# Loop order and accumulation flags of the spectral mode-mixing matmuls in the tower

A Trainium2 kernel in raw Bass, reviewed for correctness before it was run.

## The reference

~~~python
import numpy as np
import jax
import jax.numpy as jnp
def _softmax(x, axis=-1):
    return jax.nn.softmax(x, axis=axis)
def _gelu(x):
    return jax.nn.gelu(x, approximate=True)
def _silu(x):
    return jax.nn.silu(x)
def _sigmoid(x):
    return jax.nn.sigmoid(x)
def _layernorm(x, axis=-1, eps=1e-05):
    m = jnp.mean(x, axis=axis, keepdims=True)
    v = jnp.var(x, axis=axis, keepdims=True)
    return (x - m) / jnp.sqrt(v + eps)
def _scatter_add(tgt, idx, src, axis=0):
    return tgt.at[idx].add(src)
def _segment_sum(src, seg, n):
    return jax.ops.segment_sum(src, seg, n)
kernel_name = 'mk_vit_tower_d1_tok_img256_r4_409429'
def setup_inputs(seed: int=0):
    np.random.seed(seed)
    _w = jnp.asarray
    def _rec_inputs():
        import jax
        import jax.numpy as jnp
        _rk = jax.random.key(seed)
        x = -0.000596345 + 1.00056 * jax.random.normal(jax.random.fold_in(_rk, 1), (32, 64, 64, 3), jnp.float32)
        return x
    x = _rec_inputs()
    def _L0_tok_setup():
        import jax, jax.numpy as jnp
        import numpy as np
        from jax import lax
        NEG_SLOPE = 0.01
        def leaky(v):
            return jnp.where(v >= 0, v, NEG_SLOPE * v)
        key = jax.random.key(seed)
        ks = jax.random.split(key, 12)
        B, H, W = (16, 64, 64)
        width, mx, my, L, nl = (32, 16, 16, 3, 4)
        scale = 1.0 / (width * width)
        return {'x': jax.random.normal(ks[0], (B, H, W, 3), jnp.float32), 'input_grid': jax.random.uniform(ks[1], (H, W, 2), jnp.float32), 'P_w': jax.random.normal(ks[2], (5, width), jnp.float32) * 0.3, 'P_b': jax.random.normal(ks[3], (width,), jnp.float32) * 0.05, 'spec_wr': jax.random.uniform(ks[4], (nl, width, width, mx, my), jnp.float32) * scale, 'spec_wi': jax.random.uniform(ks[5], (nl, width, width, mx, my), jnp.float32) * scale, 'conv_w': jax.random.normal(ks[6], (nl, width, width, L, L), jnp.float32) * 0.05, 'conv_b': jax.random.normal(ks[7], (nl, width), jnp.float32) * 0.05, 'Q1_w': jax.random.normal(ks[8], (width, width), jnp.float32) * 0.15, 'Q1_b': jax.random.normal(ks[9], (width,), jnp.float32) * 0.05, 'Q2_w': jax.random.normal(ks[10], (width, 1), jnp.float32) * 0.15, 'Q2_b': jax.random.normal(ks[11], (1,), jnp.float32) * 0.05}
    _L0_tok_all = _L0_tok_setup()
    _L0_tok_in = {k: v for k, v in _L0_tok_all.items() if k in ('input_grid', 'P_w', 'P_b', 'spec_wr', 'spec_wi', 'conv_w', 'conv_b', 'Q1_w', 'Q1_b', 'Q2_w', 'Q2_b')}
    del _L0_tok_all
    def _L0_attn_setup():
        import jax, jax.numpy as jnp
        import numpy as np
        key = jax.random.key(seed)
        k1, k2 = jax.random.split(key)
        B, N, F = (4, 1024, 64)
        nodes = jax.random.normal(k1, (B, N, F), dtype=jnp.float32)
        limit = np.sqrt(6.0 / (F + F)).astype(np.float32)
        W = jax.random.uniform(k2, (F, F), dtype=jnp.float32, minval=-limit, maxval=limit)
        return {'nodes': nodes, 'W': W}
    _L0_attn_all = _L0_attn_setup()
    _L0_attn_in = {k: v for k, v in _L0_attn_all.items() if k in ('W',)}
    del _L0_attn_all
    def _L0_ffn_setup():
        import jax, jax.numpy as jnp
        import numpy as np
        B, S, H, NH, NE = (4, 256, 64, 4, 4)
        D = H // NH
        EPS = 1e-08
        def layernorm(x, g, b):
            m = jnp.mean(x, axis=-1, keepdims=True)
            v = jnp.mean((x - m) ** 2, axis=-1, keepdims=True)
            return (x - m) / jnp.sqrt(v + EPS) * g + b
        key = jax.random.key(seed)
        ks = jax.random.split(key, 18)
        sc = 0.05
        return {'x': jax.random.normal(ks[0], (B, S, H), jnp.float32), 'hl_w': jax.random.normal(ks[1], (NH, D, H), jnp.float32) * sc, 'hl_b': jax.random.normal(ks[2], (NH, D), jnp.float32) * sc, 'wq': jax.random.normal(ks[3], (NH, NE, D, D), jnp.float32) * sc, 'wk': jax.random.normal(ks[4], (NH, D, D), jnp.float32) * sc, 'wv': jax.random.normal(ks[5], (NH, D, D), jnp.float32) * sc, 'gate_w': jax.random.normal(ks[6], (NH, NE, NE * D), jnp.float32) * sc, 'gate_b': jax.random.normal(ks[7], (NH, NE), jnp.float32) * sc, 'ln_g': jnp.ones((D,), jnp.float32), 'ln_b': jnp.zeros((D,), jnp.float32), 'fc1_w': jax.random.normal(ks[8], (D, D), jnp.float32) * sc, 'fc1_b': jax.random.normal(ks[9], (D,), jnp.float32) * sc, 'fc2_w': jax.random.normal(ks[10], (D, D), jnp.float32) * sc, 'fc2_b': jax.random.normal(ks[11], (D,), jnp.float32) * sc, 'fnorm_g': jnp.ones((D,), jnp.float32), 'fnorm_b': jnp.zeros((D,), jnp.float32), 'fgate_w': jax.random.normal(ks[12], (NH, H), jnp.float32) * sc}
    _L0_ffn_all = _L0_ffn_setup()
    _L0_ffn_in = {k: v for k, v in _L0_ffn_all.items() if k in ('hl_w', 'hl_b', 'wq', 'wk', 'wv', 'gate_w', 'gate_b', 'ln_g', 'ln_b', 'fc1_w', 'fc1_b', 'fc2_w', 'fc2_b', 'fnorm_g', 'fnorm_b', 'fgate_w')}
    del _L0_ffn_all
    return {'x': x, 'L0_tok_input_grid': _L0_tok_in['input_grid'], 'L0_tok_P_w': _L0_tok_in['P_w'], 'L0_tok_P_b': _L0_tok_in['P_b'], 'L0_tok_spec_wr': _L0_tok_in['spec_wr'], 'L0_tok_spec_wi': _L0_tok_in['spec_wi'], 'L0_tok_conv_w': _L0_tok_in['conv_w'], 'L0_tok_conv_b': _L0_tok_in['conv_b'], 'L0_tok_Q1_w': _L0_tok_in['Q1_w'], 'L0_tok_Q1_b': _L0_tok_in['Q1_b'], 'L0_tok_Q2_w': _L0_tok_in['Q2_w'], 'L0_tok_Q2_b': _L0_tok_in['Q2_b'], 'L0_attn_W': _L0_attn_in['W'], 'L0_ffn_hl_w': _L0_ffn_in['hl_w'], 'L0_ffn_hl_b': _L0_ffn_in['hl_b'], 'L0_ffn_wq': _L0_ffn_in['wq'], 'L0_ffn_wk': _L0_ffn_in['wk'], 'L0_ffn_wv': _L0_ffn_in['wv'], 'L0_ffn_gate_w': _L0_ffn_in['gate_w'], 'L0_ffn_gate_b': _L0_ffn_in['gate_b'], 'L0_ffn_ln_g': _L0_ffn_in['ln_g'], 'L0_ffn_ln_b': _L0_ffn_in['ln_b'], 'L0_ffn_fc1_w': _L0_ffn_in['fc1_w'], 'L0_ffn_fc1_b': _L0_ffn_in['fc1_b'], 'L0_ffn_fc2_w': _L0_ffn_in['fc2_w'], 'L0_ffn_fc2_b': _L0_ffn_in['fc2_b'], 'L0_ffn_fnorm_g': _L0_ffn_in['fnorm_g'], 'L0_ffn_fnorm_b': _L0_ffn_in['fnorm_b'], 'L0_ffn_fgate_w': _L0_ffn_in['fgate_w']}
def reference(x, L0_tok_input_grid, L0_tok_P_w, L0_tok_P_b, L0_tok_spec_wr, L0_tok_spec_wi, L0_tok_conv_w, L0_tok_conv_b, L0_tok_Q1_w, L0_tok_Q1_b, L0_tok_Q2_w, L0_tok_Q2_b, L0_attn_W, L0_ffn_hl_w, L0_ffn_hl_b, L0_ffn_wq, L0_ffn_wk, L0_ffn_wv, L0_ffn_gate_w, L0_ffn_gate_b, L0_ffn_ln_g, L0_ffn_ln_b, L0_ffn_fc1_w, L0_ffn_fc1_b, L0_ffn_fc2_w, L0_ffn_fc2_b, L0_ffn_fnorm_g, L0_ffn_fnorm_b, L0_ffn_fgate_w):
    import jax
    import jax.numpy as jnp
    def _L0_tok_ref(x, input_grid, P_w, P_b, spec_wr, spec_wi, conv_w, conv_b, Q1_w, Q1_b, Q2_w, Q2_b):
        import jax, jax.numpy as jnp
        import numpy as np
        from jax import lax
        NEG_SLOPE = 0.01
        def leaky(v):
            return jnp.where(v >= 0, v, NEG_SLOPE * v)
        B, H, W, _ = x.shape
        nl, _, _, mx, my = spec_wr.shape
        grid = jnp.broadcast_to(input_grid[None], (B, H, W, input_grid.shape[-1]))
        h = jnp.concatenate([grid, x], axis=-1) @ P_w + P_b
        h = jnp.transpose(h, (0, 3, 1, 2))
        dn = ('NCHW', 'OIHW', 'NCHW')
        for i in range(nl):
            h_ft = jnp.fft.rfft2(h)
            w_c = spec_wr[i] + 1j * spec_wi[i]
            out_modes = jnp.einsum('bixy,ioxy->boxy', h_ft[:, :, :mx, :my], w_c)
            spec = jnp.fft.irfft2(out_modes, s=(H, W))
            conv = lax.conv_general_dilated(h, conv_w[i], (1, 1), 'SAME', dimension_numbers=dn)
            conv = conv + conv_b[i][None, :, None, None]
            h = leaky(spec + conv)
        h = jnp.transpose(h, (0, 2, 3, 1))
        h = leaky(h @ Q1_w + Q1_b)
        out = (h @ Q2_w + Q2_b)[..., 0]
        return out
    def _L0_attn_ref(nodes, W):
        import jax, jax.numpy as jnp
        import numpy as np
        F = nodes.shape[-1]
        norm_const = 1.0 / jnp.sqrt(jnp.asarray(F, dtype=nodes.dtype))
        x = jnp.einsum('bnf,fg->bng', nodes, W)
        prods = jnp.einsum('bnf,bmf->bnm', x, nodes)
        att_scores = jax.nn.softmax(prods * norm_const, axis=-1)
        messgs = jnp.einsum('bnm,bmf->bnf', att_scores, nodes)
        return messgs
    def _L0_ffn_ref(x, hl_w, hl_b, wq, wk, wv, gate_w, gate_b, ln_g, ln_b, fc1_w, fc1_b, fc2_w, fc2_b, fnorm_g, fnorm_b, fgate_w):
        import jax, jax.numpy as jnp
        import numpy as np
        B, S, H, NH, NE = (4, 256, 64, 4, 4)
        D = H // NH
        EPS = 1e-08
        def layernorm(x, g, b):
            m = jnp.mean(x, axis=-1, keepdims=True)
            v = jnp.mean((x - m) ** 2, axis=-1, keepdims=True)
            return (x - m) / jnp.sqrt(v + EPS) * g + b
        b, s, h = x.shape
        nh, d, _ = wk.shape
        ne = wq.shape[1]
        sx = jnp.einsum('bsh,ndh->bnsd', x, hl_w) + hl_b[None, :, None, :]
        pad = sx == 0
        q = jnp.einsum('bnsd,neod->bneso', sx, wq)
        k = jnp.einsum('bnsd,nod->bnso', sx, wk)
        v = jnp.einsum('bnsd,nod->bnso', sx, wv)
        causal = jnp.where(jnp.tril(jnp.ones((s, s), bool)), 0.0, -jnp.inf).astype(x.dtype)
        scores = jnp.einsum('bnesd,bntd->bnest', q, k) * d ** 0.5 + causal
        att = jax.nn.softmax(scores, axis=-1)
        qkv = jnp.einsum('bnest,bntd->bnesd', att, v)
        qkv = jnp.where(pad[:, :, None], 0.0, qkv)
        out = jnp.transpose(qkv, (0, 1, 3, 2, 4)).reshape(b, nh, s, ne * d)
        gs = jax.nn.softmax(jnp.einsum('bnsf,nef->bnse', out, gate_w) + gate_b[None, :, None, :], axis=-1)
        mixed = jnp.einsum('bnsed,bnse->bnsd', out.reshape(b, nh, s, ne, d), gs)
        resid = sx[jnp.arange(nh), jnp.arange(nh)]
        hn = layernorm(mixed + resid, ln_g, ln_b)
        f_n = jnp.transpose(hn, (0, 2, 1, 3)).reshape(b, s, h)
        fx = f_n.reshape(b, s, nh, d)
        pm = fx == 0
        hx = jnp.where(pm, 0.0, fx @ fc1_w.T + fc1_b)
        hx = jax.nn.relu(hx)
        hx = jnp.where(pm, 0.0, hx @ fc2_w.T + fc2_b)
        hx = layernorm(hx + fx, fnorm_g, fnorm_b)
        fout = hx.reshape(b, s, h)
        fg = jax.nn.softmax(fout @ fgate_w.T, axis=-1)
        return (fout.reshape(b, s, nh, d) * fg[..., None]).reshape(b, s, h)
    h = _L0_tok_ref(x, L0_tok_input_grid, L0_tok_P_w, L0_tok_P_b, L0_tok_spec_wr, L0_tok_spec_wi, L0_tok_conv_w, L0_tok_conv_b, L0_tok_Q1_w, L0_tok_Q1_b, L0_tok_Q2_w, L0_tok_Q2_b)
    h = h + _L0_attn_ref(_layernorm(h, axis=-1), L0_attn_W)
    h = h + _L0_ffn_ref(_layernorm(h, axis=-1), L0_ffn_hl_w, L0_ffn_hl_b, L0_ffn_wq, L0_ffn_wk, L0_ffn_wv, L0_ffn_gate_w, L0_ffn_gate_b, L0_ffn_ln_g, L0_ffn_ln_b, L0_ffn_fc1_w, L0_ffn_fc1_b, L0_ffn_fc2_w, L0_ffn_fc2_b, L0_ffn_fnorm_g, L0_ffn_fnorm_b, L0_ffn_fgate_w)
    return h
_drawn_inputs = setup_inputs
def setup_inputs(seed=0):
    import zlib
    import numpy as np
    out = dict(_drawn_inputs(seed))
    spreads = {'L0_ffn_ln_g': (1.0, 0.2),
     'L0_ffn_ln_b': (0.0, 0.1),
     'L0_ffn_fnorm_g': (1.0, 0.2),
     'L0_ffn_fnorm_b': (0.0, 0.1)}
    factors = {'L0_tok_spec_wr': 8.0,
     'L0_tok_spec_wi': 8.0,
     'L0_ffn_wq': 8.0,
     'L0_ffn_wk': 8.0,
     'L0_ffn_gate_w': 38.296,
     'L0_ffn_gate_b': 27.52,
     'L0_ffn_fc1_w': 3.335,
     'L0_ffn_fc1_b': 8.0}
    for name, (base, spread) in spreads.items():
        noise = np.random.default_rng([zlib.crc32(name.encode()), seed]).standard_normal(out[name].shape)
        drawn = base * np.exp(spread * noise) if base else spread * noise
        out[name] = jnp.asarray(drawn.astype(out[name].dtype))
    for name, factor in factors.items():
        out[name] = (out[name] * factor).astype(out[name].dtype)
    return out
~~~

## The kernel before

This version passed the check below.

Parts that the change does not touch are left out, as marked.

~~~python
from contextlib import ExitStack
import numpy as np
import concourse.bass as bass
from concourse import mybir
F32 = mybir.dt.float32
F32R = mybir.dt.float32r
ALU = mybir.AluOpType
ACT = mybir.ActivationFunctionType
AX = mybir.AxisListType
ds = bass.ds
B, H, W = 32, 64, 64
C = 32
NL = 4
MODES = 16
G = 32
PITCH = G + 1
ROW = 2 * PITCH
AREA = PITCH * ROW
PAIRS = B // 2
HALF = G * G // 2
XIN = 20
def dft_constants():
# ... lines 23 to 60 left out
def build(nc, xin_d, pw_d, pb_d, dft_d, spec_d, conv_d, convb_d, q1w_d, q1b_d, q2w_d, q2b_d, tail_d, onehot_d, causal_d, out_d):
    x_d = nc.dram_tensor("activations", [PAIRS, 128, G * ROW], F32, kind="Internal").ap()
    h_d = nc.dram_tensor("tower_out", [PAIRS, 4, 2 * G * G], F32, kind="Internal").ap()
    build_tower(nc, xin_d, pw_d, pb_d, dft_d, spec_d, conv_d, convb_d, q1w_d, q1b_d, q2w_d, q2b_d, x_d, h_d)
    build_tail(nc, h_d, tail_d, onehot_d, causal_d, out_d)
def build_tower(nc, xin_d, pw_d, pb_d, dft_d, spec_d, conv_d, convb_d, q1w_d, q1b_d, q2w_d, q2b_d, x_d, h_d):
    with ExitStack() as ctx:
        def sb(name, shape, dt=F32):
            return ctx.enter_context(nc.sbuf_tensor(name, shape, dt))
        def sem(name):
            return ctx.enter_context(nc.semaphore(name))
# ... lines 72 to 106 left out
        psum = ctx.enter_context(nc.psum_tensor("psum", [128, 8, HALF], F32))
# ... lines 108 to 110 left out
        ap_ = psum[:, 6, 0:256]
        yp = psum[:, 7, :]
        zp = psum[:, :, :].rearrange("p a b -> p (a b)")
        s_const = sem("s_const")
        s_const2 = sem("s_const2")
        s_zero = sem("s_zero")
        s_past = sem("s_past")
        s_zhalo = sem("s_zhalo")
        s_zxin = sem("s_zxin")
        s_zspec = [sem("s_zspec0"), sem("s_zspec1")]
        s_xin = [sem("s_xin0"), sem("s_xin1")]
        s_pw = sem("s_pw")
        s_xhi = sem("s_xhi")
        s_xlo = sem("s_xlo")
        s_acc = sem("s_acc")
        s_bias = sem("s_bias")
        s_x = sem("s_x")
        s_store = [sem("s_store0"), sem("s_store1")]
        s_raw = sem("s_raw")
        s_hi = sem("s_hi")
        s_lo = sem("s_lo")
        s_xt = sem("s_xt")
        s_fx = sem("s_fx")
        s_ft = sem("s_ft")
        s_fy = sem("s_fy")
        s_spec = sem("s_spec")
        s_w = sem("s_w")
        s_neg = sem("s_neg")
        s_cw = sem("s_cw")
        s_cwhi = sem("s_cwhi")
        s_cwlo = sem("s_cwlo")
        s_mix = sem("s_mix")
        s_zt = sem("s_zt")
        s_v = sem("s_v")
        s_vt = sem("s_vt")
        s_h1 = sem("s_h1")
        s_h1b = sem("s_h1b")
        s_hid = sem("s_hid")
        s_y = sem("s_y")
        s_h = sem("s_h")
        s_hst = [sem("s_hst0"), sem("s_hst1")]
        block = ctx.enter_context(nc.Block())
        parts = [slice(0, AREA // 2), slice(AREA // 2, AREA)]
        def reached(eng, which, n):
            if not (isinstance(n, int) and n <= 0):
                eng.wait_ge(which, n)
        def over_pairs(eng, pair, after=None):
            pair(0, 0, True)
            pair(1, 1, False)
            with eng.Fori(1, PAIRS // 2) as it:
                pair(it * 2, 0, False)
                pair(it * 2 + 1, 1, False)
        def over_layers(eng, layer):
            with eng.Fori(0, NL - 1) as l:
                layer(l, False)
            layer(NL - 1, True)
        @block.sync
        def _(sp):
            for dst, src in ((pw[:], pw_d), (pb[:], pb_d), (dft[:], dft_d)):
                sp.dma_start(dst, src).then_inc(s_const, 16)
            sp.wait_ge(s_zxin, 2)
            def load_pair(p, k):
                for g in range(4):
                    sp.dma_start(xin[32 * g:32 * g + XIN, k], xin_d[:, ds(p * 2, 2), :]).then_inc(s_xin[k], 16)
            load_pair(0, 0)
            load_pair(1, 1)
            for dst, src in ((q1w[:], q1w_d), (q1b[:], q1b_d), (q2w[:], q2w_d), (q2b[:], q2b_d),
                             (conv_bias[:], convb_d)):
                sp.dma_start(dst, src).then_inc(s_const2, 16)
            sp.dma_start(wspec[:, :, 1:3, :], spec_d[0]).then_inc(s_w, 16)
            sp.dma_start(conv_stage[:], conv_d[0]).then_inc(s_cw, 16)
            with sp.Fori(1, PAIRS // 2) as it:
                for k in range(2):
                    sp.wait_ge(s_xhi, it * 2 + (k - 1))
                    sp.wait_ge(s_xlo, it * 2 + (k - 1))
                    load_pair(it * 2 + k, k)
            def load_halo(p):
                for s in range(2):
                    for r in range(2):
                        n = G * ROW - (s and r)
                        off = r * ROW + s
                        d = (1 - s) * 64 + (1 - r) * 32
                        g = s * 64 + r * 32
                        sp.dma_start(halo[d:d + 32, off:off + n],
                                     x_d[ds(p, 1), g:g + 32, 0:n].rearrange("a p n -> (a p) n")
                                     ).then_inc(s_raw, 16)
            def layer(l, last):
                for k in range(2):
                    sp.wait_ge(s_store[k], (l + 1) * (16 * PAIRS // 2))
                sp.sem_inc(s_past, 1)
                sp.wait_ge(s_acc, (l + 1) * (4 * PAIRS))
                sp.wait_ge(s_zhalo, 1)
                load_halo(0)
                if not last:
                    sp.wait_ge(s_mix, l + 1)
                    sp.dma_start(wspec[:, :, 1:3, :],
                                 spec_d[ds(l + 1, 1)].rearrange("a p n t o -> (a p) n t o")).then_inc(s_w, 16)
                    sp.wait_ge(s_cwlo, l + 1)
                    sp.wait_ge(s_cwhi, l + 1)
                    sp.dma_start(conv_stage[:],
                                 conv_d[ds(l + 1, 1)].rearrange("a p s n -> (a p) s n")).then_inc(s_cw, 16)
                with sp.Fori(1, PAIRS) as p:
                    sp.wait_ge(s_hi, l * B + p * 2)
                    sp.wait_ge(s_lo, l * B + p * 2)
                    load_halo(p)
            over_layers(sp, layer)
        @block.gpsimd
        def _(pool):
            nc.gpsimd.memset(xin[:, 0], 0.0).then_inc(s_zxin, 1)
            nc.gpsimd.memset(x_now[:, :, :, G:PITCH], 0.0).then_inc(s_zero, 1)
            nc.gpsimd.memset(halo[:], 0.0).then_inc(s_zhalo, 1)
            def store_pair(T, p, k):
                pool.wait_ge(s_x, T * 4 + 4)
                pool.dma_start(x_d[ds(p, 1)].rearrange("a p n -> (a p) n"),
                               x_now[:, k].rearrange("p i j -> p (i j)")).then_inc(s_store[k], 16)
            def negate(l):
                pool.wait_ge(s_w, (l + 1) * 16)
                pool.sem_inc(s_past, 1)
                nc.gpsimd.tensor_scalar(wspec[:, :, 0, :], wspec[:, :, 2, :], -1.0, None,
                                        ALU.mult).then_inc(s_neg, 1)
            def input_lo(p, k):
                pool.wait_ge(s_xhi, p + 1)
                reached(pool, s_xlo, p)
                nc.gpsimd.tensor_tensor(xin_part[k][64:128], xin[64:128, k], xin_part[k][64:128].bitcast(F32),
                                        ALU.subtract).then_inc(s_xlo, 1)
            pool.wait_ge(s_zhalo, 1)
            pool.wait_ge(s_zero, 1)
            input_lo(0, 0)
            input_lo(1, 1)
            pool.wait_ge(s_xlo, 2)
            nc.gpsimd.memset(spec[:, :, 0:MODES], 0.0).then_inc(s_zspec[0], 1)
            pool.wait_ge(s_zspec[0], 1)
            store_pair(0, 0, 0)
            with pool.Fori(1, PAIRS // 2) as it:
                for k in range(2):
                    input_lo(it * 2 + k, k)
                    store_pair(it * 2 + (k - 1), it * 2 + (k - 1), 1 - k)
            store_pair(PAIRS - 1, PAIRS - 1, 1)
            negate(0)
            with pool.Fori(0, NL - 1) as l:
                negate(l + 1)
                with pool.Fori(0, PAIRS // 2) as it:
                    for k in range(2):
                        store_pair(l * PAIRS + (it * 2 + (k + PAIRS)), it * 2 + k, k)
            with pool.Fori(0, PAIRS // 2) as it:
                for k in range(2):
                    pool.wait_ge(s_h, it * 2 + k + 1)
                    for u in range(4):
                        pool.dma_start(h_d[ds(it * 2 + k, 1), :, HALF * u:HALF * u + HALF]
                                       .rearrange("a p n -> (a p) n"),
                                       h_now[32 * u:32 * u + 4, k, :]).then_inc(s_hst[k], 16)
            for k in range(2):
                pool.wait_ge(s_hst[k], PAIRS // 2 * 4 * 16)
                pool.wait_ge(s_store[k], NL * PAIRS // 2 * 16)
        @block.tensor
        def _(pe):
            mm = nc.tensor.matmul
            def rows_forward(T, xt=xt):
                pe.wait_ge(s_xt, T * 2 + 2)
                reached(pe, s_ft, T)
                for h in range(2):
                    for m in range(2):
                        z = mm(fxp[64 * m:64 * m + 64, h, :], ex, xt[:, 32 * h + m:32 * h + 32:2, :],
                               start=True, stop=True)
                z.then_inc(s_fx, 1)
            def columns_forward(T):
                pe.wait_ge(s_ft, T + 1)
                reached(pe, s_spec, T)
                for kyb in range(4):
                    for ri in range(2):
                        for h in range(2):
                            k0 = ri * MODES + 4 * kyb + 2 * h
                            z = mm(ap_[64 * h:64 * h + 64, 64 * kyb:64 * kyb + 64],
                                   ft[:, k0:k0 + 2, :].rearrange("p a c -> p (a c)"), ey[:, ri, :],
                                   start=(ri == 0), stop=(ri == 1))
                z.then_inc(s_fy, 1)
            def project(T, k, first):
                pe.wait_ge(s_xlo, T + 1)
                for u in range(4):
                    if not (first and u < 2):
                        pe.wait_ge(s_x, T * 4 + (u - 1))
                    mm(acc[u % 2], pw_part[:], xin_part[k][:, :, 256 * u:256 * u + 256].rearrange("p m (i j) -> p i m j", j=G),
                       start=True, stop=True).then_inc(s_acc, 1)
                    if u == 1 and not (isinstance(T, int) and T < 2):
                        columns_forward(T - 2)
                if not first:
                    rows_forward(T - 1, (xt_odd, xt)[k])
            pe.wait_ge(s_const, 16 * 3)
            pe.wait_ge(s_pw, 2)
            over_pairs(pe, project)
            columns_forward(PAIRS - 2)
            rows_forward(PAIRS - 1, xt_odd)
            columns_forward(PAIRS - 1)
            pe.wait_ge(s_const2, 16 * 5)
            def mix(l):
                pe.wait_ge(s_spec, (l + 1) * PAIRS)
                pe.wait_ge(s_neg, l + 1)
                pe.wait_ge(s_x, (l + 1) * (4 * PAIRS))
                pe.sem_inc(s_past, 1)
                for kx in range(MODES):
                    for im in range(2):
                        col = (2 * kx + im) * 128
                        for ri in range(2):
                            for kyb in range(4):
                                z = mm(zp[32 * kyb:32 * kyb + 32, col:col + 128],
                                       wspec[:, kyb * MODES + kx, 1 + im - ri, :],
                                       spec[:, kyb, 2 * kx + ri].rearrange("p q b -> p (q b)"),
                                       start=(ri == 0), stop=(ri == 1))
                z.then_inc(s_mix, 1)
            def columns_back(l, p):
                for m in range(4):
                    z = mm(vp[:, 256 * m:256 * m + 256], iy[:, m, :],
                           zt[:, :, ds(p * 2, 2), :].rearrange("p k b o -> p k (b o)"), start=True, stop=True)
                z.then_inc(s_v, 1)
            def conv_units(l, p, k, units):
                T = l * PAIRS + p
                for u in units:
                    pe.wait_ge(s_x, T * 4 + (4 * PAIRS + u - 1))
                    if u == 0:
                        pe.wait_ge(s_hi, T * 2 + 2)
                        pe.wait_ge(s_lo, T * 2 + 2)
                    first = True
                    for wts, img in ((conv_hi, halo_hi), (conv_lo, halo_hi), (conv_hi, halo_lo)):
                        grid = img[:, k].rearrange("p (i j) -> p i j", j=PITCH)
                        for t in range(4):
                            di, dj = t // 2, t % 2
                            mm(acc[u % 2], wts[:, t, :], grid[:, 16 * u + 2 * di:16 * u + 2 * di + 16, dj:dj + G],
                               start=first, stop=False, skip_group_check=True)
                            first = False
                    if u == 0:
                        pe.wait_ge(s_vt, T + 1)
                    for ih in range(4):
                        for s in range(2):
                            z = mm(acc[u % 2][64 * s:64 * s + 64, 128 * ih:128 * ih + 128],
                                   vt[:, k, 4 * u + ih].rearrange("p r o -> p (r o)"), ix[:, s, :],
                                   start=False, stop=True, skip_group_check=True)
                    z.then_inc(s_acc, 1)
            def head_hidden(p, k):
                for u in range(4):
                    pe.wait_ge(s_x, p * 4 + (NL * PAIRS * 4 + u + 1))
                    if u >= 2:
                        pe.wait_ge(s_hid, p * 4 + (u - 1))
                    mm(fxp[:, u % 2, :], q1w[:], x_now[:, k, 16 * u:16 * u + 16, 0:G],
                       start=True, stop=True).then_inc(s_h1, 1)
            def head_out(p):
                pe.wait_ge(s_hid, p * 4 + 4)
                reached(pe, s_h, p)
                for u in range(4):
                    z = mm(yp[32 * u:32 * u + 4, :], q2w[:], hid[:, u, :], start=True, stop=True)
                z.then_inc(s_y, 1)
            def layer(l, last):
                mix(l)
                pe.wait_ge(s_zt, l * 4 + 4)
                pe.wait_ge(s_cwhi, l + 1)
                pe.wait_ge(s_cwlo, l + 1)
                def pair(p, k, first):
                    columns_back(l, p)
                    conv_units(l, p, k, (0, 1))
                    if last and not first:
                        head_hidden(p - 1, 1 - k)
                    elif not first:
                        rows_forward(l * PAIRS + p + (PAIRS - 1))
                    conv_units(l, p, k, (2, 3))
                    if last and not first:
                        head_out(p - 1)
                    elif not first:
                        columns_forward(l * PAIRS + p + (PAIRS - 1))
                over_pairs(pe, pair)
                if last:
                    head_hidden(PAIRS - 1, 1)
                    head_out(PAIRS - 1)
                else:
                    rows_forward(l * PAIRS + (2 * PAIRS - 1))
                    columns_forward(l * PAIRS + (2 * PAIRS - 1))
            over_layers(pe, layer)
        @block.scalar
        def _(act):
            copy = nc.scalar.activation
            def spectrum(T, b):
                act.wait_ge(s_fy, T + 1)
                for q in range(4):
                    g = slice(32 * q, 32 * q + 32)
                    z = copy(spec[g, :, :, q, ds(b, 2)],
                             ap_[g, :].rearrange("p (k b f) -> p k f b", k=4, b=2), ACT.Identity)
                z.then_inc(s_spec, 1)
            def input_hi(p, k, after):
                act.wait_ge(s_xin[k], (p + (2 - k)) * 32)
                if after:
                    act.wait_ge(s_acc, p * 4 - 4)
                copy(xin_part[k], xin[:, k], ACT.Identity).then_inc(s_xhi, 1)
            def project(T, k, first, more=True):
                for u in range(4):
                    act.wait_ge(s_acc, T * 4 + u + 1)
                    if u == 0 and not (isinstance(T, int) and T < 2):
                        act.wait_ge(s_store[k], (T - k) * 8)
                        act.wait_ge(s_xt, T * 2 - 2)
                    copy(x_now[:, k, 16 * u:16 * u + 16, 0:G],
                         acc[u % 2].rearrange("p (i j) -> p i j", j=G), ACT.Identity,
                         bias=pb[:]).then_inc(s_x, 1)
                if not isinstance(T, int):
                    spectrum(T - 2, T * 2 - 4)
                if more:
                    input_hi(T + 2, k, True)
            act.wait_ge(s_const, 16 * 3)
            copy(pw_part[:], pw[:], ACT.Identity).then_inc(s_pw, 1)
            act.wait_ge(s_zxin, 2)
            input_hi(0, 0, False)
            input_hi(1, 1, False)
            act.wait_ge(s_zero, 1)
            project(0, 0, True)
            for z in s_zspec:
                act.wait_ge(z, 1)
            project(1, 1, False)
            with act.Fori(1, PAIRS // 2 - 1) as it:
                project(it * 2, 0, False)
                project(it * 2 + 1, 1, False)
            for T in (PAIRS - 2, PAIRS - 1):
                project(T, T % 2, False, more=False)
                spectrum(T - 2, T * 2 - 4)
            spectrum(PAIRS - 2, B - 4)
            spectrum(PAIRS - 1, B - 2)
            act.wait_ge(s_const2, 16 * 5)
            def split_hi(T, k, m):
                act.wait_ge(s_raw, (T + 1) * 64)
                act.wait_ge(s_acc, T * 4 + (4 * PAIRS - 4))
                copy(halo_hi[:, k, parts[m]], halo[:, parts[m]], ACT.Identity).then_inc(s_hi, 1)
            def add_bias(T, u):
                act.wait_ge(s_acc, T * 4 + (4 * PAIRS + u + 1))
                copy(biased[:, u % 2, :], acc[u % 2], ACT.Identity, bias=bias_now[:]).then_inc(s_bias, 1)
            def head_bias(p, u):
                act.wait_ge(s_h1, p * 4 + u + 1)
                copy(hbiased[:, u % 2, :], fxp[:, u % 2, :], ACT.Identity, bias=q1b[:]).then_inc(s_h1b, 1)
            def head_read(p, k, early):
                act.wait_ge(s_y, p + 1)
                if not early:
                    act.wait_ge(s_hst[k], (p - k) * 32)
                for u in range(4):
                    z = copy(h_now[32 * u:32 * u + 4, k, :], yp[32 * u:32 * u + 4, :], ACT.Identity,
                             bias=q2b[32 * u:32 * u + 4, :])
                z.then_inc(s_h, 1)
            def layer(l, last):
                act.wait_ge(s_cw, (l + 1) * 16)
                act.wait_ge(s_acc, (l + 1) * (4 * PAIRS))
                copy(conv_hi[:], conv_stage[:], ACT.Identity).then_inc(s_cwhi, 1)
                act.wait_ge(s_cwlo, l + 1)
                split_hi(l * PAIRS, 0, 0)
                split_hi(l * PAIRS, 0, 1)
                def pair(p, k, first, more=True):
                    T = l * PAIRS + p
                    add_bias(T, 0)
                    add_bias(T, 1)
                    if last and not first:
                        for u in range(4):
                            head_bias(p - 1, u)
                    if more:
                        split_hi(T + 1, 1 - k, 0)
                    add_bias(T, 2)
                    add_bias(T, 3)
                    if more:
                        split_hi(T + 1, 1 - k, 1)
                    if last and not first:
                        head_read(p - 1, 1 - k, isinstance(p, int) and p < 3)
                    elif not first:
                        spectrum(T + (PAIRS - 1), p * 2 - 2)
                pair(0, 0, True)
                pair(1, 1, False)
                with act.Fori(1, PAIRS // 2 - 1) as it:
                    pair(it * 2, 0, False)
                    pair(it * 2 + 1, 1, False)
                pair(PAIRS - 2, 0, False)
                pair(PAIRS - 1, 1, False, more=False)
                if last:
                    for u in range(4):
                        head_bias(PAIRS - 1, u)
                    head_read(PAIRS - 1, 1, False)
                else:
                    spectrum(l * PAIRS + (2 * PAIRS - 1), B - 2)
            over_layers(act, layer)
        @block.vector
        def _(dve):
            vec = nc.vector
            vec.memset(xin[:, 1], 0.0).then_inc(s_zxin, 1)
            def turn_x(T, k, h, xt=xt, ring=1):
                dve.wait_ge(s_x, T * 4 + 2 * h + 2)
                reached(dve, s_fx, T - (ring - 1))
                vec.transpose(xt[:, 32 * h:32 * h + 32, :],
                              x_now[:, k, 32 * h:32 * h + 32, 0:G]).then_inc(s_xt, 1)
            def turn_rows(T):
                dve.wait_ge(s_fx, T + 1)
                reached(dve, s_fy, T)
                vec.transpose(ft[:].rearrange("p k c -> p c k"),
                              fxp.rearrange("p a b -> p (a b)").rearrange("p (i c) -> p c i", c=C)
                              ).then_inc(s_ft, 1)
            def project(T, k, first):
                if not (isinstance(T, int) and T < 2):
                    turn_rows(T - 2)
                turn_x(T, k, 0, (xt, xt_odd)[k], 2)
                turn_x(T, k, 1, (xt, xt_odd)[k], 2)
            dve.wait_ge(s_const, 16 * 3)
            dve.wait_ge(s_pw, 1)
            for g in (32, 96):
                z = vec.tensor_tensor(pw_part[g:g + 32, :], pw[g:g + 32, :], pw_part[g:g + 32, :].bitcast(F32),
                                      ALU.subtract)
            z.then_inc(s_pw, 1)
            project(0, 0, True)
            vec.memset(spec[:, :, MODES:2 * MODES], 0.0).then_inc(s_zspec[1], 1)
            project(1, 1, False)
            with dve.Fori(1, PAIRS // 2) as it:
# ... lines 519 to 544 left out
            def layer(l, last):
# ... lines 546 to 555 left out
                def pair(p, k, first, more=True):
                    T = l * PAIRS + p
# ... lines 558 to 576 left out
                    if not last:
                        turn_x(T + PAIRS, k, 1)
                pair(0, 0, True)
                pair(1, 1, False)
                with dve.Fori(1, PAIRS // 2 - 1) as it:
# ... lines 582 to 591 left out
NH, NE, D = 4, 4, 16
TOKENS = B * H // 128 * W
NEG = -1e30
TAIL = [("ident", 128), ("w_attn", 128), ("hl", 128), ("hl_b", 1), ("wq", 256), ("wk", 64), ("wvi", 128),
        ("kmask", 4), ("vmask", 4), ("gate", 32), ("gate_b", 16), ("fc1", 128), ("fc1_b", D), ("fc2", 128),
        ("fc2_b", D), ("ln_g", D), ("ln_b", D), ("fnorm_g", D), ("fnorm_b", D), ("fgate", 8), ("fold", 64)]
def build_tail(nc, h_d, tail_d, onehot_d, causal_d, out_d):
    with ExitStack() as ctx:
        def sb(name, shape, dt=F32):
            return ctx.enter_context(nc.sbuf_tensor(name, shape, dt))
        def sem(name):
            return ctx.enter_context(nc.semaphore(name))
# ... lines 604 to 633 left out
        psum = ctx.enter_context(nc.psum_tensor("t_psum", [128, 8, 512], F32))
# ... lines 635 to 679 left out
        CHUNK = 8
# ... lines 681 to 701 left out
        def _(pe):
# ... lines 703 to 714 left out
            for h in range(2):
                t = mm(bank(2 + h), c["w_attn"], zT[:, 4 * h:4 * h + 4, :], start=True, stop=True)
            t.then_inc(s_u, 1)
            pe.wait_ge(s_uc, 1)
            for bp in range(16):
                for b2 in range(2):
                    g = slice(64 * (bp % 2), 64 * (bp % 2) + 64)
                    k, col = bp // 2, slice(64 * b2, 64 * b2 + 64)
                    t = mm(bank(4 + bp % 2)[64 * b2:64 * b2 + 64, 64 * k:64 * k + 64], uT[g, k, col], zT[g, k, col],
                           start=True, stop=True)
            t.then_inc(s_s1, 1)
            pe.wait_ge(s_exp, 1)
# ... lines 727 to 730 left out
            for bp in range(16):
                t = mm(bank(6, 2)[:, 64 * bp:64 * bp + 64], ebdT[:, bp, :], z[:, bp, :], start=True, stop=True)
            t.then_inc(s_msg, 1)
            turn(z, 2)
            for k in range(4):
                mm(bank(2 + k)[0:64, :], c["hl"][:, 64 * (k // 2):64 * (k // 2) + 64],
                   zT[:, 4 * (k % 2):4 * (k % 2) + 4, :], start=True, stop=True).then_inc(s_mm, 1)
            pe.wait_ge(s_mc, 4)
            toks = lambda k: sxT[:, CHUNK * k:CHUNK * k + CHUNK, :]
            for k in range(4):
                for e in range(NE):
# ... lines 742 to 744 left out
                    mm(bank((6 + e) % 8)[0:64, :], c["wq"][0:64, 64 * e:64 * e + 64], toks(k),
                       start=True, stop=True).then_inc(s_mm, 1)
                mm(bank(2 + k)[0:64, :], c["wk"][0:64, :], toks(k), start=True, stop=True).then_inc(s_mm, 1)
            pe.wait_ge(s_vc, 4)
            for k in range(8):
                if k >= 4:
                    pe.wait_ge(s_vc, k + 1)
                for i in range(4):
                    img = 4 * k + i
                    for dup in range(2):
                        t = mm(bank(2 + k % 4)[64 * dup:64 * dup + 64, 128 * i:128 * i + 128],
                               sxT[:, img, :], c["wvi"][0:64, :], start=True, stop=True)
                t.then_inc(s_mm, 1)
            pe.wait_ge(s_mc, 20)
            pe.wait_ge(s_vc, 12)
            for i in range(B + 5):
                if i < B:
                    if i >= 2:
                        pe.wait_ge(s_df, i - 1)
                    for eh in range(2):
                        t = mm(bank(i % 2)[:, 256 * eh:256 * eh + 256],
                               lq[:, i, 2 * eh:2 * eh + 2, :].rearrange("p a b -> p (a b)"),
                               kr[:, i].rearrange("p a b -> p (a b)"), start=True, stop=True)
                    t.then_inc(s_sc, 1)
                if 1 <= i <= B:
# ... lines 770 to 776 left out
                if 2 <= i <= B + 1:
# ... lines 778 to 781 left out
                    for k in range(4):
                        t = mm(bank(4 + j % 2)[:, 34 * k:34 * k + 34], probT[:, j % 2, 128 * k:128 * k + 128],
                               vbd[:, j, k % 2, :], start=True, stop=True)
                    t.then_inc(s_av, 1)
                if 4 <= i <= B + 3:
# ... lines 787 to 801 left out
            for k in range(2):
                for b2 in range(2):
                    t = mm(bank(4 + k)[64 * b2:64 * b2 + 64, :], c["fold"],
                           mixed[:].rearrange("p (k c b) n -> p k c b n", k=2, b=2)[:, k, :, b2, :],
                           start=True, stop=True)
            t.then_inc(s_fold, 1)
            for n, (w, width) in enumerate((("fc1", 128), ("fc2", 128), ("fgate", 8))):
                turn(z if n != 1 else xc, 3 + n)
                for k in range(8):
                    t = mm(bank(2, 2)[:, width * k:width * k + width], zT[:, k, :], c[w], start=True, stop=True)
                t.then_inc(s_f, 1)
        @block.scalar
# ... lines 814 to 875 left out
        def _(dve):
# ... lines 877 to 882 left out
            def wide(a, n):
                return a.unsqueeze(2).to_broadcast([128, a.shape[1], n])
            def normalise(src, out, n, m, eps, count, last=True):
                total, mean, var, root, inv = (small[:, k, 0:m] for k in range(5))
                cen = xc[:].rearrange("p a b -> p (a b)").rearrange("p (m n) -> p m n", n=n)
# ... lines 888 to 1030 left out
def tail_inputs(t):
# ... lines 1032 to 1070 left out
    row = lambda a: np.tile(a.reshape(1, -1), (128, 1))
# ... lines 1072 to 1077 left out
    p["fold"] = np.tile(np.eye(64, dtype=np.float32), (2, 1))
    onehot = np.tile(np.eye(64, dtype=np.float32)[:, None, :], (1, B, NE)).reshape(64, B, NE * H)
    causal = np.where(np.tri(H, dtype=bool), 0.0, NEG).astype(np.float32)
    causal = np.tile(causal[:, None, :], (1, B, NH)).reshape(64, B, NH * H)
    return {"tail": np.concatenate([p[n] for n, _ in TAIL], axis=1), "onehot": onehot, "causal": causal}
def tower_inputs(t):
# ... lines 1084 to 1096 left out
    for di in range(2):
        for dj in range(2):
            for r1 in range(2):
                for s1 in range(2):
                    for r in range(2):
                        for s in range(2):
                            ky, kx = 2 * di + r1 - r, 2 * dj + s1 - s
                            if 0 <= ky < 3 and 0 <= kx < 3:
                                conv[:, s1, r1, :, di, dj, s, r, :] = conv_w[:, :, :, ky, kx].transpose(0, 2, 1)
    spec = np.stack([np.asarray(t["L0_tok_spec_wr"]), np.asarray(t["L0_tok_spec_wi"])])
    spec = spec.reshape(2, NL, C, C, MODES, 4, 4).transpose(1, 6, 2, 5, 4, 0, 3)
    four = lambda b: np.tile(np.asarray(b).reshape(-1), 4).reshape(128, 1)
    return {
        "xin": xin.reshape(XIN, B, G * G),
        "pw": np.tile(per_pixel(np.asarray(t["L0_tok_P_w"]), 32), (4, 1)),
# ... lines 1112 to 1115 left out
        "convb": np.ascontiguousarray(np.tile(np.asarray(t["L0_tok_conv_b"]), (1, 4)).T),
# ... lines 1117 to 1119 left out
        "q2b": np.tile(np.asarray(t["L0_tok_Q2_b"]).reshape(-1), 128).reshape(128, 1),
    }
def kernel(**inputs):
# ... lines 1123 to 1127 left out
    for name, a in laid.items():
        arrays[f"in_{name}"] = np.ascontiguousarray(a)
        args.append(nc.dram_tensor(f"in_{name}", a.shape, mybir.dt.from_np(a.dtype), kind="ExternalInput").ap())
    args.append(nc.dram_tensor("out", (B, H, W), F32, kind="ExternalOutput").ap())
# ... lines 1132 to 1135 left out
~~~

## The change

The complex mixing step multiplies each retained Fourier mode by its spectral weight, producing a real and an imaginary output from two accumulating matmuls each. The change makes the input part `ri` the outer loop and the output part `im` the inner one. All eight products of one moving operand half then run together, before the eight of the other half are accumulated on top. Since the real and imaginary groups are now open together, the matmuls carry `skip_group_check=True`, as the convolution's matmuls already do.

~~~diff
--- before.py
+++ after.py
@@ -307,16 +307,16 @@
                 pe.wait_ge(s_neg, l + 1)
                 pe.wait_ge(s_x, (l + 1) * (4 * PAIRS))
                 pe.sem_inc(s_past, 1)
                 for kx in range(MODES):
-                    for im in range(2):
-                        col = (2 * kx + im) * 128
-                        for ri in range(2):
+                    for ri in range(2):
+                        for im in range(2):
+                            col = (2 * kx + im) * 128
                             for kyb in range(4):
                                 z = mm(zp[32 * kyb:32 * kyb + 32, col:col + 128],
                                        wspec[:, kyb * MODES + kx, 1 + im - ri, :],
                                        spec[:, kyb, 2 * kx + ri].rearrange("p q b -> p (q b)"),
-                                       start=(ri == 0), stop=(ri == 1))
+                                       start=(ri == 0), stop=(ri == 1), skip_group_check=True)
                 z.then_inc(s_mix, 1)
             def columns_back(l, p):
                 for m in range(4):
                     z = mm(vp[:, 256 * m:256 * m + 256], iy[:, m, :],
~~~

## The check

The check is the build for the chip, then a run in the instruction-level simulator with its race detector on. The run must end, and the outputs must be finite and agree with the reference within bounds. The ways it can end:

A. it passes
B. a data race: two accesses to the same memory (SBUF, PSUM or DRAM) that nothing orders, a PSUM bank conflict among them
C. a semaphore race: a wait that different increments can meet, or an increment or clear that is not ordered with a wait and can change what the wait sees
D. deadlock or hang: instructions wait on each other for ever, whether the build finds the cycle, the simulator stops, or the run times out
E. NaN or inf turns up in an output or on the way
F. wrong values: finite, but they differ from the reference by more than the check allows
G. a read of memory that was never written or still holds another tile's data, or an access out of bounds
H. the build refuses the kernel: no space, an operand or instruction that the hardware rules do not allow, or a check of the builder such as low-precision accumulation
I. the chip stops the program with an error

## The review, before the run

**What the change touches.** Only `mix(l)` on the tensor engine differs. The set of matmuls, their operands and their outputs are the same. The order and the check flag are new.

**Synchronisation, unchanged and sound.**
- `z.then_inc(s_mix, 1)` still sits on the last matmul issued (kx=15, ri=1, im=1, kyb=3). Matmuls finish in order, so one increment per layer covers all 256.
- The reload of `wspec` waits with `sp.wait_ge(s_mix, l + 1)`, which comes after every read of the weights.
- `spec` is rewritten by `spectrum`, which waits on `s_fy`. The tensor engine raises `s_fy` from `columns_forward`, which follows `mix` in its own program.
- `zp` covers all eight banks. Before writing, `mix` waits for `s_spec` at (l+1)*16 and `s_x` at (l+1)*64. These cover the reads of `ap_` and `acc` and, through the `s_ft`/`s_fy` chain, of `fxp`.
- `columns_back` follows `pe.wait_ge(s_zt, l * 4 + 4)`, so `zp` has been drained before `vp` overwrites it.
- No semaphore count changes, and no cross-engine access is added.

**Indices.** `1 + im - ri` picks wr and -wi for the real output, and wi and wr for the imaginary one. Shapes are K=128, M=32, N=128. Nothing leaves its bank.

**Accumulation bits: the place that deserves the least trust.** A bank holds 512 fp32 columns and `col = (2 * kx + im) * 128`. For any kx, the im=0 and im=1 outputs are adjacent 128-column blocks of the same bank. For each kyb they also share the same 32-partition quadrant. The Trainium skill's page "PSUM — Partial Sum Buffer" says that a start matmul clears the written bits of the whole 2 KiB bank over the quadrants it writes. It leaves the data alone, and a later non-start matmul overwrites wherever the bit is clear.

Take kx=0, kyb=0, with block A = columns 0..127 (real) and B = columns 128..255 (imaginary):
1. ri=0, im=0, start: A = wr·hr, and A's bits are set.
2. ri=0, im=1, start: B = wi·hr. The start clears the bank's bits in this quadrant, including A's, and then sets B's.
3. ri=1, im=0, no start: A's bits are clear, so A is overwritten with -wi·hi. The product wr·hr is lost.
4. ri=1, im=1, no start: B's bits are set, so B = wi·hr + wr·hi, which is correct.

Every real output in all 16 kx, four quadrants and four layers becomes -wi·hi alone. The old order finished A's ri=1 before B started, so clearing A's bits afterwards did no harm.

Here `skip_group_check=True` silences the objection to two open groups in one zero region. The bits behave the same. In `conv_units` the flag is harmless because each bank has a single starting matmul, which covers all 128 partitions and all 512 columns of `acc[u % 2]`, and every later one uses `start=False`. That condition does not hold here.

**Does it show?** The lost data is finite, so no NaN appears. At DC hi is zero, so the real coefficient vanishes altogether. The reference scales `spec_wr` and `spec_wi` by 8. With a mean weight near 0.004 summed over 32 channels that have positive means after the leaky step, the loss is a few per cent of the activations per layer. Four layers, a row layernorm and softmax attention then carry it on. The kernel splits its convolution into hi/lo products to keep accuracy well below that, so the error should exceed the bounds.

**What could save it.** It would pass only if the simulator cleared bits solely under the written columns, or if the bounds were very loose. A build refusal is unlikely.

Chances: A 5%, B 1%, C 0.5%, D 0.5%, E 1%, F 89%, G 1%, H 1.5%, I 0.5%.

Forecast: F

## The result

The version gave wrong values.

~~~text
output 0 (32, 64, 64): relative error 2.486e-01 (under 2e-2 is asked for); farthest at (3, 26, 34): -0.8092939853668213 for -1.6876165866851807
~~~

## The repair

A later version passed the same check. Against the failing version:

~~~diff
--- before.py
+++ after.py
@@ -259,18 +259,21 @@
                         pool.dma_start(h_d[ds(it * 2 + k, 1), :, HALF * u:HALF * u + HALF]
                                        .rearrange("a p n -> (a p) n"),
                                        h_now[32 * u:32 * u + 4, k, :]).then_inc(s_hst[k], 16)
             for k in range(2):
                 pool.wait_ge(s_hst[k], PAIRS // 2 * 4 * 16)
                 pool.wait_ge(s_store[k], NL * PAIRS // 2 * 16)
         @block.tensor
         def _(pe):
             mm = nc.tensor.matmul
+            def stay_busy(n):
+                for _ in range(n):
+                    mm(yp[:, 0:128], dft[:, 0:128], dft[:, 0:128], start=True, stop=True)
             def rows_forward(T, xt=xt):
                 pe.wait_ge(s_xt, T * 2 + 2)
                 reached(pe, s_ft, T)
                 for h in range(2):
                     for m in range(2):
                         z = mm(fxp[64 * m:64 * m + 64, h, :], ex, xt[:, 32 * h + m:32 * h + 32:2, :],
                                start=True, stop=True)
                 z.then_inc(s_fx, 1)
             def columns_forward(T):
@@ -289,39 +292,43 @@
                 for u in range(4):
                     if not (first and u < 2):
                         pe.wait_ge(s_x, T * 4 + (u - 1))
                     mm(acc[u % 2], pw_part[:], xin_part[k][:, :, 256 * u:256 * u + 256].rearrange("p m (i j) -> p i m j", j=G),
                        start=True, stop=True).then_inc(s_acc, 1)
                     if u == 1 and not (isinstance(T, int) and T < 2):
                         columns_forward(T - 2)
                 if not first:
                     rows_forward(T - 1, (xt_odd, xt)[k])
+                    stay_busy(4)
             pe.wait_ge(s_const, 16 * 3)
             pe.wait_ge(s_pw, 2)
             over_pairs(pe, project)
             columns_forward(PAIRS - 2)
+            stay_busy(6)
             rows_forward(PAIRS - 1, xt_odd)
+            stay_busy(6)
             columns_forward(PAIRS - 1)
+            stay_busy(6)
             pe.wait_ge(s_const2, 16 * 5)
             def mix(l):
                 pe.wait_ge(s_spec, (l + 1) * PAIRS)
                 pe.wait_ge(s_neg, l + 1)
                 pe.wait_ge(s_x, (l + 1) * (4 * PAIRS))
                 pe.sem_inc(s_past, 1)
                 for kx in range(MODES):
-                    for ri in range(2):
-                        for im in range(2):
-                            col = (2 * kx + im) * 128
+                    for im in range(2):
+                        col = (2 * kx + im) * 128
+                        for ri in range(2):
                             for kyb in range(4):
                                 z = mm(zp[32 * kyb:32 * kyb + 32, col:col + 128],
                                        wspec[:, kyb * MODES + kx, 1 + im - ri, :],
                                        spec[:, kyb, 2 * kx + ri].rearrange("p q b -> p (q b)"),
-                                       start=(ri == 0), stop=(ri == 1), skip_group_check=True)
+                                       start=(ri == 0), stop=(ri == 1))
                 z.then_inc(s_mix, 1)
             def columns_back(l, p):
                 for m in range(4):
                     z = mm(vp[:, 256 * m:256 * m + 256], iy[:, m, :],
                            zt[:, :, ds(p * 2, 2), :].rearrange("p k b o -> p k (b o)"), start=True, stop=True)
                 z.then_inc(s_v, 1)
             def conv_units(l, p, k, units):
                 T = l * PAIRS + p
                 for u in units:
@@ -374,20 +381,23 @@
                     if last and not first:
                         head_out(p - 1)
                     elif not first:
                         columns_forward(l * PAIRS + p + (PAIRS - 1))
                 over_pairs(pe, pair)
                 if last:
                     head_hidden(PAIRS - 1, 1)
                     head_out(PAIRS - 1)
                 else:
+                    stay_busy(6)
                     rows_forward(l * PAIRS + (2 * PAIRS - 1))
+                    stay_busy(6)
                     columns_forward(l * PAIRS + (2 * PAIRS - 1))
+                    stay_busy(6)
             over_layers(pe, layer)
         @block.scalar
         def _(act):
             copy = nc.scalar.activation
             def spectrum(T, b):
                 act.wait_ge(s_fy, T + 1)
                 for q in range(4):
                     g = slice(32 * q, 32 * q + 32)
                     z = copy(spec[g, :, :, q, ds(b, 2)],
~~~

## Which parts matter

Each of these was run through the same check:

- only the part of the repair at lines 268 to 268 (from `def rows_forward(T, xt=xt):`) of the failing version: gave wrong values, as before
- only the part of the repair at lines 311 to 313 (from `for ri in range(2):`) of the failing version: passed the check

## Why

**The fault.** The failing version makes `for ri in range(2):` the outer loop and `for im in range(2):` the inner one, and keeps `start=(ri == 0), stop=(ri == 1)`. The real output (im=0) and the imaginary output (im=1) of one kx are therefore both open at once.

The outputs are `zp[32 * kyb:32 * kyb + 32, col:col + 128]` with `col = (2 * kx + im) * 128`. A bank holds 512 fp32 columns, and 2·kx·128 is a multiple of 256. So both 128-column blocks of a kx always lie in the same bank, and for one kyb they lie in the same 32-partition quadrant.

The Trainium skill's page "PSUM — Partial Sum Buffer" says that a start matmul clears the written bits over its whole bank in the quadrants it writes. The data stays, but a later non-start matmul overwrites wherever the bit is clear. Counted out for kx=0, kyb=0, with A = columns 0–127 and B = columns 128–255:

1. ri=0, im=0, start: A = wr·hr, and A's bits are set.
2. ri=0, im=1, start: the bits of A are cleared, B = wi·hr, and B's bits are set.
3. ri=1, im=0, no start: A's bits are clear, so A becomes −wi·hi and wr·hr is gone.
4. ri=1, im=1, no start: B's bits are set, so B = wi·hr + wr·hi, which is right.

Every kx and kyb of every layer follows this pattern, so the real half of each mixed coefficient lacks its wr·hr product. The lost values are replaced by finite ones. The output is therefore finite and wrong: relative error 2.486e-01 where under 2e-2 is asked for.

**The flag.** The failing version also adds `skip_group_check=True`. By its name and by the description of the change it turns off the check on open groups; nothing shown has it touch the bits. The new order without the flag is not run.

**What cures it.** The repair puts `for im in range(2):` and `col` back outside `for ri in range(2):`. Block A then receives both of its products before B's start matmul clears the bits, and clearing the bits of a finished sum does no harm. Restoring only lines 311 to 313 passed the check. The flag sits on a later line, outside that part, so it was still set in that run. The loop order alone is the cure, and it corrects the accumulation rather than hiding it.

**What is unrelated.** Adding only the part at line 268, the definition of `stay_busy`, gave wrong values as before. The `stay_busy` calls write `yp[:, 0:128]` and feed nothing into the mix. They were not run on their own, but the passing partial run did not have them. Removing the flag is not needed for the pass either. It does give these matmuls the check on open groups back.

**Not settled.** No intermediate coefficient is printed, so the missing wr·hr product is derived from the bit rules and the passing loop order, not observed. An alternative that keeps the ri loop outside the im loop, both inside the kx loop, would start only where ri and im are both 0, so that B's first write finds clear bits and overwrites. That follows an idiom on the same skill page for groups in disjoint columns, and is not run.

## On a chip

Yes, it would also do harm on a chip. The Trainium skill's PSUM page reports, as measured on trn2, that a second start matmul in the same bank and quadrant makes the first group's next matmul overwrite its partial sum, with no error raised, so the chip would give silently wrong numbers. No run on a chip is shown.

## The review in hindsight

The forecast was F, and the partial run, which passed with the loop order alone restored, agrees with the cause it named. The deciding step was placing the two outputs by number: 512 columns to a bank and `col = (2 * kx + im) * 128`, so the im=0 and im=1 blocks share a bank and, for each kyb, a quadrant. Stepping through the four matmuls then showed which product is lost. It also separated `skip_group_check=True` from the fault, as the passing run, with the flag still set, bears out.

The weak step was the size of the error. "a few per cent of the activations per layer" rested on assumed channel means (the mean weight near 0.004 does follow from the inputs), and that left the verdict leaning on an unknown bound. The final error was 2.486e-01, more than ten times the limit. What the code settles without magnitudes is that one of the two products in every real coefficient is missing, in all four layers; how far that moves the output still needs an estimate, and no per-layer error is printed to test the one given.

## What to carry to other kernels

When loops around accumulating matmuls are reordered, list which groups become open at the same time and compute the bank and the 32-partition quadrant of each output. Disjoint columns do not protect a group, because a start matmul clears the written bits of the whole bank in the quadrants it writes. Treat a newly added `skip_group_check=True` as a cue to check that no start matmul touches a bank and quadrant in which another sum is already begun and unfinished.
